# A change to a kernel

A Trainium2 kernel in raw Bass. Each change is traced through the code before it is run; then its result is given, and at the end why.

## The inputs

From the reference program:

~~~python
kernel_name = 'mk_gps_d4_gnn_r16_3df359'
~~~

The reference program's inputs, by name, type and shape:

~~~text
x: float32 [512, 768]
src: int32 [16384]
dst: int32 [16384]
L0_gnn_W1: float32 [768, 6144]
L0_gnn_a_src1: float32 [8, 768]
L0_gnn_a_dst1: float32 [8, 768]
L0_gnn_b1: float32 [6144]
L0_gnn_W2: float32 [6144, 768]
L0_gnn_a_src2: float32 [1, 768]
L0_gnn_a_dst2: float32 [1, 768]
L0_gnn_b2: float32 [768]
L0_mix_ln1_g: float32 [768]
L0_mix_ln1_b: float32 [768]
L0_mix_qkv_w: float32 [768, 2304]
L0_mix_qkv_b: float32 [2304]
L0_mix_w_orf: float32 [12, 64, 384]
L0_mix_proj_w: float32 [768, 768]
L0_mix_proj_b: float32 [768]
L0_mix_ln2_g: float32 [768]
L0_mix_ln2_b: float32 [768]
L0_mix_fc1_w: float32 [768, 3072]
L0_mix_fc1_b: float32 [3072]
L0_mix_fc2_w: float32 [3072, 768]
L0_mix_fc2_b: float32 [768]
L0_ffn_input_ids: int32 [1, 128]
L0_ffn_gate_w: float32 [768, 8]
L0_ffn_gate_bias: float32 [8]
L0_ffn_w1: float32 [8, 768, 192]
L0_ffn_w2: float32 [8, 192, 768]
L0_ffn_w3: float32 [8, 768, 192]
L0_ffn_w1s: float32 [768, 192]
L0_ffn_w2s: float32 [192, 768]
L0_ffn_w3s: float32 [768, 192]
L1_gnn_W1: float32 [768, 768]
L1_gnn_a_src1: float32 [8, 96]
L1_gnn_a_dst1: float32 [8, 96]
L1_gnn_b1: float32 [768]
L1_gnn_W2: float32 [768, 768]
L1_gnn_a_src2: float32 [1, 768]
L1_gnn_a_dst2: float32 [1, 768]
L1_gnn_b2: float32 [768]
L1_mix_ln_gamma: float32 [768]
L1_mix_ln_beta: float32 [768]
L1_mix_w_qkv: float32 [2304, 768]
L1_mix_w_proj: float32 [768, 768]
L1_mix_b_proj: float32 [768]
L1_ffn_fc1_w: float32 [192, 768]
L1_ffn_fc1_b: float32 [192]
L1_ffn_fc2_w: float32 [768, 192]
L1_ffn_fc2_b: float32 [768]
L1_ffn_gate_pair: float32 [6, 2, 768]
L1_ffn_atom_in_w: float32 [5, 192, 768]
L1_ffn_atom_in_b: float32 [5, 192]
L1_ffn_atom_out_w: float32 [5, 768, 192]
L1_ffn_atom_out_b: float32 [5, 768]
L1_ffn_balance_bias: float32 [6, 2]
L2_gnn_W: float32 [768, 768]
L2_gnn_b: float32 [768]
L2_mix_Wq: float32 [768, 768]
L2_mix_bq: float32 [768]
L2_mix_Wk: float32 [768, 768]
L2_mix_bk: float32 [768]
L2_mix_Wv: float32 [768, 768]
L2_mix_bv: float32 [768]
L2_mix_Wo: float32 [768, 768]
L2_mix_bo: float32 [768]
L2_ffn_shared_gate: float32 [768, 1536]
L2_ffn_shared_up: float32 [768, 1536]
L2_ffn_shared_down: float32 [1536, 768]
L2_ffn_routed_gate: float32 [3, 768, 1536]
L2_ffn_routed_up: float32 [3, 768, 1536]
L2_ffn_routed_down: float32 [3, 1536, 768]
L2_ffn_router_w: float32 [768, 3]
L2_ffn_routing_bias: float32 [3]
L3_gnn_W: float32 [768, 768]
L3_gnn_b: float32 [768]
L3_mix_qkv_w: float32 [768, 2304]
L3_mix_qkv_b: float32 [2304]
L3_mix_proj_w: float32 [768, 768]
L3_mix_proj_b: float32 [768]
L3_mix_fc1_w: float32 [768, 3072]
L3_mix_fc1_b: float32 [3072]
L3_mix_fc2_w: float32 [3072, 768]
L3_mix_fc2_b: float32 [768]
L3_mix_ln1_w: float32 [768]
L3_mix_ln1_b: float32 [768]
L3_mix_ln2_w: float32 [768]
L3_mix_ln2_b: float32 [768]
L3_ffn_router_w: float32 [768, 8]
L3_ffn_w1: float32 [8, 768, 192]
L3_ffn_b1: float32 [8, 192]
L3_ffn_w2: float32 [8, 192, 768]
L3_ffn_b2: float32 [8, 768]
~~~

## The kernel

This version passes the check below. Parts that the changes do not touch are left out, as marked.

~~~python
from contextlib import ExitStack, contextmanager
import concourse.bass as bass
import numpy as np
from concourse import mybir
F32 = mybir.dt.float32
F32R = mybir.dt.float32r
BF16 = mybir.dt.bfloat16
I32 = mybir.dt.int32
I16 = mybir.dt.int16
ALU = mybir.AluOpType
ACT = mybir.ActivationFunctionType
AX_X = mybir.AxisListType.X
P = 128
N = 512
D = 768
KC = D // P
NT = N // P
EDGES = 16384
EC = EDGES // P
HEADS = 12
HD = D // HEADS
# ... lines 22 to 25 left out
NCLS = 6
# ... lines 27 to 44 left out
NSMALL = 32
ROW_L0, ROW_L0B, ROW_L1, ROW_L1B, ROW_KV0, ROW_KV1, ROW_KV2, ROW_KV3, NROWS = 0, 8, 9, 10, 11, 12, 13, 14, 15
V_GATE, V_ROUTE, V_BAL, NVEC = 0, 8, 12, 24
TURNS = dict(mix0=3 + 1 + 8, gnn0=16, ffn0=7, mix1=4, gnn1=2, ffn1=4, gnn2=1, mix2=4, ffn2=24, mix3=4, gnn3=1, mlp3=8, ffn3=6)
WHOLE = ("ffn1", "ffn3")
class Side:
# ... lines 51 to 53 left out
    def due(self, sem, k=1):
        n = self.seen[sem.name] = self.seen.get(sem.name, 0) + k
        return n if self.i is None else self.i * self.per.get(sem.name, 0) + n
    def coming(self, sem):
        n = self.seen.get(sem.name, 0) + 1
        return n if self.i is None else self.i * self.per.get(sem.name, 0) + n
    def step(self, ins):
        ins.then_inc(self.own, 1)
        self.eng.wait_ge(self.own, self.due(self.own))
    @contextmanager
    def loop(self, what, n):
        key = f"{what}/{self.name}"
        self.per = self.events.get(key, {})
        before, held = dict(self.seen), dict(self.pending)
        with self.eng.Fori(0, n) as i:
            self.i = i
            yield i
            self.i = None
        per = {s: v - before.get(s, 0) for s, v in self.seen.items() if v != before.get(s, 0)}
        check_events(key, per, self.per)
        assert held == self.pending, (key, held, self.pending)
        for s, v in per.items():
            self.seen[s] += (n - 1) * v
# ... lines 77 to 83 stand in the diff
    "mlp0/pe": {"dve_to_pe": 6, "bank_free_by_dve4": 1, "bank_free_by_dve5": 1, "bank_free_by_dve0": 1, "bank_free_by_dve1": 1, "bank_free_by_dve2": 1, "bank_free_by_dve3": 1, "w_split": 12},
# ... lines 85 to 91 stand in the diff
        "bank_free_by_dve3": 1, "bank_free_by_dve4": 1, "bank_free_by_dve5": 1, "act_to_dve": 6},
    "gat0/pe": {"dve_to_pe": 13, "bank_free_by_dve4": 2, "bank_free_by_dve5": 2, "bank_free_by_dve6": 2,
        "bank_free_by_dve0": 3, "bank_free_by_dve1": 3, "bank_free_by_dve2": 2, "bank_free_by_dve3": 2,
        "w_split": 12, "bank_free_by_act3": 2, "bank_free_by_act4": 1, "bank_free_by_act5": 1,
        "bank_free_by_act0": 2, "bank_free_by_act1": 2, "bank_free_by_act2": 2},
    "gat0/act": {"dve_to_act": 17, "tile_for_act": 10, "bank_free_by_act3": 2, "bank_free_by_act4": 1,
        "bank_free_by_act5": 1, "bank_free_by_act0": 2, "bank_free_by_act1": 2, "bank_free_by_act2": 2,
        "rows_free": 1},
    "gat0/dve": {"dve_own": 16, "tile_for_dve": 16, "bank_free_by_dve0": 3, "bank_free_by_dve1": 3,
# ... lines 101 to 106 left out
    "experts0/act": {"dve_to_act": 6, "tile_for_act": 6, "bank_free_by_act0": 1, "bank_free_by_act1": 1,
        "bank_free_by_act2": 1, "bank_free_by_act3": 1, "bank_free_by_act4": 1, "bank_free_by_act5": 1},
    "experts0/dve": {"tile_for_dve": 18, "bank_free_by_dve0": 2, "bank_free_by_dve1": 2, "bank_free_by_dve2": 2,
# ... lines 110 to 117 left out
    "attention1/act": {"dve_to_act": 6, "tile_for_act": 2, "bank_free_by_act3": 1, "bank_free_by_act0": 1},
    "gat1/act": {"tile_for_act": 4, "bank_free_by_act2": 1, "bank_free_by_act3": 1, "bank_free_by_act4": 1,
        "bank_free_by_act5": 1},
    "attention1/dve": {"dve_own": 2, "tile_for_dve": 10, "bank_free_by_dve0": 1, "bank_free_by_dve1": 2,
        "bank_free_by_dve2": 1, "bank_free_by_dve3": 1, "bank_free_by_dve4": 2, "bank_free_by_dve5": 1,
        "act_to_dve": 8, "bank_free_by_dve6": 1, "bank_free_by_dve7": 1},
    "gat1/dve": {"dve_own": 22, "tile_for_dve": 4, "bank_free_by_dve0": 1, "bank_free_by_dve1": 1, "act_to_dve": 8,
# ... lines 125 to 136 left out
    "attention2/act": {"dve_to_act": 6, "tile_for_act": 2, "bank_free_by_act3": 1, "bank_free_by_act0": 1},
    "experts2/act": {"dve_to_act": 6, "tile_for_act": 6, "bank_free_by_act3": 1, "bank_free_by_act4": 1,
        "bank_free_by_act5": 1, "bank_free_by_act0": 1, "bank_free_by_act1": 1, "bank_free_by_act2": 1},
    "attention3/act": {"dve_to_act": 6, "tile_for_act": 2, "bank_free_by_act3": 1, "bank_free_by_act0": 1},
# ... lines 141 to 144 left out
    "experts2/dve": {"tile_for_dve": 13, "bank_free_by_dve0": 2, "bank_free_by_dve1": 2, "bank_free_by_dve2": 2,
        "bank_free_by_dve3": 2, "bank_free_by_dve4": 2, "bank_free_by_dve5": 2, "act_to_dve": 6,
        "bank_free_by_dve6": 1},
# ... lines 148 to 150 left out
    "mlp3/dve": {"tile_for_dve": 6, "bank_free_by_dve0": 1, "bank_free_by_dve1": 1, "bank_free_by_dve2": 1,
        "bank_free_by_dve3": 1, "bank_free_by_dve4": 1, "bank_free_by_dve5": 1, "act_to_dve": 6},
}
def build(nc, t, out, only=None, LOOP_EVENTS={}):
# ... lines 155 to 163 left out
    with ctx:
        def sb(name, shape, dt=F32, where=ctx):
            return where.enter_context(nc.sbuf_tensor(name, shape, dt))
        def sem(name):
            return ctx.enter_context(nc.semaphore(name))
# ... lines 169 to 171 left out
        x = sb("x", [P, KC, N])
        acc = sb("acc", [P, KC, N])
        scr = sb("scr", [P, KC, N])
        aux = sb("aux", [P, 4, N])
        with ExitStack() as s:
            A, B, H = ((sb(f"{n}_hi", [P, KC, N], F32R, s), sb(f"{n}_lo", [P, KC, N], F32R, s)) for n in "ABH")
        exp_02, head_f, exp_1 = ((sb(f"{n}_0", [P, KC, N]), sb(f"{n}_1", [P, KC, N])) for n in ("exp_02", "head_f", "exp_1"))
        row = sb("row", [P, N])
        rows = sb("rows", [P, 2, D])
        cols = sb("cols", [P, NCOL])
        small = sb("small", [P, KC, NSMALL])
        small_hi = sb("small_hi", [P, KC, NSMALL], F32R)
        small_lo = sb("small_lo", [P, KC, NSMALL], F32R)
        vecs = sb("vecs", [P, NVEC])
        counts = sb("counts", [P, NT, N], I16)
        no_edge = sb("no_edge", [P, NT, N], BF16)
        junk = sb("junk", [1, 16])
        ident = sb("ident", [P, P])
        ones = sb("ones", [P, P])
# ... lines 191 to 194 left out
        with ExitStack() as s:
            e_hi = sb("e_hi", [P, NT, N], F32R, s)
            e_lo = sb("e_lo", [P, NT, N], F32R, s)
        with ExitStack() as s:
            edge_w = [sb(f"edge_w{u}", [P, NT, N], F32, s) for u in range(2)]
        with ExitStack() as s:
            iota = sb("iota", [P, N], I16, s)
            src_i = sb("src_i", [P, EC], I32, s)
# ... lines 203 to 209 stand in the diff
            orf = sb("orf", [P, 4, ORF], F32, s)
            k_feat = sb("k_feat", [P, NT, ORF], F32, s)
        with ExitStack() as s:
            k_n = sb("k_n", [P, 2, NT, P], F32, s)
            v_n = sb("v_n", [P, 2, NT, P + 2], F32, s)
            q_t = sb("q_t", [P, 2, N], F32, s)
# ... lines 216 to 218 left out
        with ExitStack() as s:
            gate_s = sb("gate_s", [P, 12, NT, 8], F32, s)
            comb_n = sb("comb_n", [P, NT, 16], F32, s)
            with ExitStack() as s2:
                comb_t = sb("comb_t", [16, N], F32, s2)
# ... lines 224 to 231 left out
        ps = ctx.enter_context(nc.psum_tensor("ps", [P, 8, N], F32))
        scr_n = scr[:, :, :].rearrange("p k n -> p (k n)").rearrange("p (m d) -> p m d", m=NT)
        hidden = exp_1[0]
        head_n = [v[:, :, :].rearrange("p k n -> p (k n)")[:, 0:2 * GAT * C2].rearrange(
# ... lines 236 to 241 stand in the diff
        raw_used = sem("raw_used")
        tile_for = {"act": sem("tile_for_act"), "dve": sem("tile_for_dve")}
        bank_free = {r: [sem(f"bank_free_by_{r}{b}") for b in range(8)] for r in ("act", "dve")}
        act_to_dve, act_to_pe = sem("act_to_dve"), sem("act_to_pe")
        dve_to_act, dve_to_pe = sem("dve_to_act"), sem("dve_to_pe")
        rows_free, orf_free = sem("rows_free"), sem("orf_free")
# ... lines 248 to 254 stand in the diff
                sp.dma_start(raw[:, b // 3, b % 3], t["stream"][bass.ds(n * 6 + b, 1)].rearrange(
                    "o p (k c) -> (o p) k c", k=KC)).then_inc(raw_in[b], 16)
            for b in range(6):
                load(0, b)
            freed = raw_used if stretches[0][2] else w_split
            for n, (first, count, whole, before) in enumerate(stretches):
# ... lines 261 to 270 left out
        def _(pool):
            pool.memset(ident[:, :], 0.0).then_inc(pool_done, 1)
            pool.wait_ge(pool_done, 1)
            pool.affine_select(out=ident[:, :], in_=ident[:, :], compare_op=ALU.not_equal, fill=1.0, base=0,
                               pattern=[[-1, P]], channel_multiplier=1).then_inc(setup_done, 1)
            pool.iota(iota[:, :], pattern=[[1, N]], base=0, channel_multiplier=0).then_inc(setup_done, 1)
            pool.memset(ones[:, :], 1.0).then_inc(setup_done, 1)
# ... lines 278 to 284 stand in the diff
                    pool.wait_ge(w_used, n * 6 + (b - 5))
                pool.tensor_scalar(w_hi[:, b // 3, b % 3], raw[:, b // 3, b % 3], 1.0, 1.0, ALU.mult, ALU.mult)\
                    .then_inc(w_high, 1)
                pool.wait_ge(w_high, n * 6 + (b + 1))
                pool.tensor_tensor(w_lo[:, b // 3, b % 3], raw[:, b // 3, b % 3], w_hi[:, b // 3, b % 3], ALU.subtract)\
                    .then_inc(w_split, 1)
            pool.wait_ge(setup_done, n_setup)
# ... lines 292 to 297 left out
        def _(pe):
            S = Side(pe, "pe", None, LOOP_EVENTS)
            S.pending = {}
            def use(b):
                if S.pending.get(b):
                    reader = S.pending.pop(b)
                    pe.wait_ge(bank_free[reader][b], S.due(bank_free[reader][b]))
            def done(mm, b, reader):
                mm.then_inc(tile_for[reader], 1)
                S.pending[b] = reader
# ... lines 308 to 310 left out
            def blocks_used(n=1, last=True):
# ... lines 312 to 314 left out
                pe.matmul(ps[0:2, 7, 0:2], ones_b[:, :], ones_b[:, :], start=True, stop=True,
                          skip_group_check=True).then_inc(w_used, n)
            def whole_block(turn, b):
                pe.wait_ge(raw_in[b], turn * 16 + 16)
            def whole_block_used():
                pe.matmul(ps[0:2, 7, 0:2], ones_b[:, :], ones_b[:, :], start=True, stop=True,
                          skip_group_check=True).then_inc(raw_used, 1)
            def first_turn(p):
                return sum(TURNS[q] for q in parts[:parts.index(p)])
            def mm3(o, wh, wl, xh, xl, first, last):
                mm = pe.matmul(o, wh, xh, start=first, stop=False, skip_group_check=True)
# ... lines 326 to 338 left out
            def chunks_due():
                return [S.due(dve_to_pe) for k in range(KC)]
# ... lines 341 to 359 left out
            def turn_n(X, reader, mid=None, since=None, last=True):
# ... lines 361 to 375 left out
                for g in range(1 if since else 0, 2):
                    blocks(3)
                    for m in range(NT):
# ... lines 379 to 385 left out
                        done(mm3_, b, reader)
# ... lines 387 to 389 left out
            def graph_t(reader):
                hn = [B[h][:, :, :].rearrange("p k n -> p (k n)").rearrange("p (m d) -> p m d", m=NT) for h in range(2)]
                for j in range(KC):
# ... lines 393 to 396 left out
                    done(mm, j, reader)
            def norm(since=None):
                use(6)
                for j in range(KC):
                    if since:
                        pe.wait_ge(dve_to_pe, since[j])
                    elif j in S.pending:
                        pe.wait_ge(bank_free["dve"][j], S.seen.get(bank_free["dve"][j].name, 0) + 1)
                    mm = pe.matmul(ps[:, 6], ones[:, :], norm_src[0][:, j], start=j == 0, stop=j == KC - 1,
                                   skip_group_check=True)
                done(mm, 6, "dve")
                use(7)
                for j in range(KC):
                    pe.wait_ge(act_to_pe, S.due(act_to_pe))
                    mm = pe.matmul(ps[:, 7], ones[:, :], aux[:, j % 4], start=j == 0, stop=j == KC - 1,
                                   skip_group_check=True)
                    if j < 2:
                        mm.then_inc(tile_for["act"], 1)
                done(mm, 7, "dve")
                normed[:] = chunks_due()
# ... lines 417 to 422 stand in the diff
                use(b)
                done(pe.matmul(ps[:, b], ones[:, :], aux[:, :, block * P:block * P + P], start=True, stop=True), b, reader)
            def gat_rows(g):
                if g == 0:
                    bcast(6, "dve")
# ... lines 428 to 430 left out
            def gat_den():
                use(6)
                for m in range(NT):
                    pe.wait_ge(dve_to_pe, S.due(dve_to_pe))
                    pe.matmul(ps[:, 6], ones_r[:, :], e_hi[:, m], start=m == 0, stop=False, skip_group_check=True)
                    mm = pe.matmul(ps[:, 6], ones_r[:, :], e_lo[:, m], start=False, stop=m == NT - 1,
                                   skip_group_check=True)
                done(mm, 6, "dve")
            def linear_attention(X, what):
                with S.loop(what, 3) as i:
                    for g in range(2):
                        blocks(2)
                        for m in range(NT):
# ... lines 444 to 448 left out
                            for k in range(KC):
                                if g == m == 0:
                                    pe.wait_ge(dve_to_pe, normed[k])
                                mm = mm3(o, X[0][:, k, c], X[1][:, k, c], w_hi[:, g, 0:2, k], w_lo[:, g, 0:2, k],
                                         k == 0, k == KC - 1)
                            if m % 2 == 1:
                                done(mm, b, "dve")
# ... lines 456 to 459 left out
                    for g in range(2):
                        pe.wait_ge(dve_to_pe, S.due(dve_to_pe))
                        use(6 + g)
                        for m in range(NT):
                            mm = pe.matmul(ps[:, 6 + g, 0:P + 2], k_n[:, g, m], v_n[:, g, m], start=m == 0, stop=m == NT - 1,
                                           skip_group_check=True)
                        done(mm, 6 + g, "dve")
                    for g in range(2):
                        pe.wait_ge(bank_free["dve"][6 + g], S.coming(bank_free["dve"][6 + g]))
# ... lines 469 to 475 left out
            def performer(X, what):
                for b in range(3, 8):
                    use(b)
                with S.loop(what, 3) as i:
                    for g in range(2):
# ... lines 481 to 495 left out
                        for h in range(2):
                            w = orf[:, 2 * g + h]
                            pe.wait_ge(act_to_pe, S.due(act_to_pe))
# ... lines 499 to 520 left out
                            for r in range(3):
                                mm = pe.matmul(ps[:, h], ktv[:, r], scr[:, 3 + r], start=r == 0, stop=r == 2,
                                               skip_group_check=True)
# ... lines 524 to 533 left out
            def router_n(X, c0, n):
                use(6)
                for m in range(NT):
                    for k in range(KC):
                        if m == 0:
                            pe.wait_ge(dve_to_pe, normed[k])
# ... lines 540 to 543 left out
            def combine_rows():
# ... lines 545 to 548 left out
                done(mm, 6, "dve")
            def experts(X, what, n, per_chunk):
                with S.loop(what, n) as i:
                    turn_t(X, "act", normed, last=False)
                    pe.wait_ge(dve_to_pe, S.due(dve_to_pe))
                    if not per_chunk:
                        use(6)
                        done(pe.matmul(ps[:, 6], sel_now[:, 0:P], comb_t[:, :], start=True, stop=True), 6, "dve")
                    for g in range(2):
                        for j in range(3):
# ... lines 559 to 561 left out
                            if per_chunk:
                                use(6)
                                done(pe.matmul(ps[:, 6], sel_now[:, f * P:f * P + P], comb_t[:, :], start=True, stop=True),
                                     6, "dve")
                            blocks_used(1, False)
                    turn_t(H, "dve", chunks_due())
            def transposes(src, reader, dst_tile_free=True):
                for j in range(KC):
# ... lines 570 to 572 left out
                    done(mm, j, reader)
            def degrees():
                pe.wait_ge(dve_to_pe, S.due(dve_to_pe))
                use(6)
                for m in range(NT):
                    mm = pe.matmul(ps[:, 6], ones[:, :], aux[:, m], start=m == 0, stop=m == NT - 1, skip_group_check=True)
                done(mm, 6, "dve")
            def to_nodes(src):
                for g in range(2):
                    for m in range(NT):
                        b = (4 * g + m) % 6
                        use(b)
                        for c in range(3):
                            mm = pe.transpose(ps[:, b, c * P:c * P + P], src[:, 3 * g + c, m * P:m * P + P], ident[:, :])
# ... lines 587 to 603 stand in the diff
            for m in range(NT):
                use(4 + m % 2)
                for k in range(NT):
                    mm = pe.transpose(ps[:, 4 + m % 2, k * P:k * P + P], aux[:, k, m * P:m * P + P], ident[:, :])
                done(mm, 4 + m % 2, "dve")
            def unpend():
                for b in list(S.pending):
                    use(b)
            def part(p):
                return p in parts
            def norm_of(src, since=None):
# ... lines 615 to 622 stand in the diff
                gelu_mlp(B, "mlp0")
            if part("gnn0"):
                turn_n(A, "act", since=normed)
                gat_rows(0)
                gat_rows(1)
# ... lines 628 to 630 left out
                with S.loop("gat0", GAT - 1) as i:
                    head = chunks_due()
                    turn_n(A, "act", last=False)
# ... lines 634 to 638 left out
                turn_n(H, "dve", since=chunks_due())
# ... lines 640 to 643 left out
            if part("ffn0"):
                norm_of(x)
                router_n(A, R0, 8)
                combine_rows()
                experts(A, "experts0", 2, True)
                for j in range(2):
                    blocks()
                    tile_t(j, 0, j, A, "act")
                    blocks_used(1, False)
                pe.wait_ge(dve_to_pe, S.due(dve_to_pe))
                for j in range(2):
                    blocks()
                    tile_t(j, (2 + j) // 3, (2 + j) % 3, A, "dve")
                    use(6)
                    done(pe.matmul(ps[:, 6], sel_now[:, j * P:j * P + P], comb_t[:, :], start=True, stop=True), 6, "dve")
# ... lines 659 to 702 left out
            if part("ffn1"):
# ... lines 704 to 711 left out
                for n in range(2):
                    for f in range(KC):
# ... lines 714 to 717 left out
                        for k in range(KC):
                            if q == 0:
                                pe.wait_ge(dve_to_pe, normed[k])
# ... lines 721 to 725 left out
                for n in range(2):
                    for f in range(KC):
                        whole_block(turn + 2 + n, f)
                        if n == 0:
                            use(f)
                            for k in range(2):
                                if f == 0:
                                    pe.wait_ge(act_to_pe, S.due(act_to_pe))
                                mm = pe.matmul(ps[:, f], raw[:, f // 3, f % 3, k], scr[:, k], start=k == 0, stop=k == 1,
                                               skip_group_check=True)
# ... lines 736 to 771 left out
            if part("ffn3"):
# ... lines 773 to 792 left out
                for n in range(3):
                    for f in range(KC):
                        q = 6 * n + f
                        whole_block(turn + n, f)
                        if q < 16:
                            use(f)
                            c = slice(64 * (q // 2), 64 * (q // 2) + 64)
                            for k in range(KC):
                                if q == 0:
                                    pe.wait_ge(act_to_pe, S.due(act_to_pe))
# ... lines 803 to 806 left out
                for n in range(3):
                    if n == 0:
                        pe.wait_ge(act_to_pe, S.due(act_to_pe))
                    for f in range(KC):
                        whole_block(turn + 3 + n, f)
                        use(f)
                        for e in range(3 * n, min(3 * n + 3, 8)):
                            for h in range(2):
                                k, q = 2 * (e - 3 * n) + h, 2 * e + h
                                mm = pe.matmul(ps[:, f, e * 64:e * 64 + 64], raw[:, f // 3, f % 3, k],
                                               hidden[:, q // 8, q % 8 * 64:q % 8 * 64 + 64], start=h == 0, stop=h == 1,
                                               skip_group_check=True)
# ... lines 819 to 826 left out
                pe.wait_ge(act_to_pe, S.due(act_to_pe))
# ... lines 828 to 831 left out
        def _(act):
# ... lines 833 to 835 left out
            def freed(ins, b):
                ins.then_inc(bank_free["act"][b], 1)
                act.wait_ge(bank_free["act"][b], S.due(bank_free["act"][b]))
            def mark(sem):
                marks[0] = (marks[0] + 1) % 7
                act.activation(junk[:, marks[0]:marks[0] + 1], ones[0:1, 0:1], ACT.Copy).then_inc(sem, 1)
# ... lines 842 to 848 left out
            def col(name, n=0):
                c = COL[name] + n
                return cols[:, c:c + 1] if isinstance(c, int) else cols[:, bass.ds(c, 1)]
# ... lines 852 to 854 left out
            def norm(src, dst, X, beta=None):
                for j in range(KC):
# ... lines 857 to 859 left out
                    act.activation(aux[:, j % 4], scr[:, j], ACT.Square).then_inc(act_to_pe, 1)
                act.wait_ge(dve_to_act, S.due(dve_to_act))
                act.activation(row[:, :], row[:, :], ACT.Sqrt).then_inc(act_to_dve, 1)
# ... lines 863 to 867 left out
            def norm_twice(beta):
                for j in range(KC):
                    act.wait_ge(dve_to_act, S.due(dve_to_act))
                    if j >= 4:
                        act.wait_ge(tile_for["act"], S.due(tile_for["act"]))
                    act.activation(aux[:, j % 4], scr[:, j], ACT.Square).then_inc(act_to_pe, 1)
                act.wait_ge(dve_to_act, S.due(dve_to_act))
                act.activation(aux[:, 0], aux[:, 0], ACT.Sqrt).then_inc(act_to_dve, 1)
                act.wait_ge(dve_to_act, S.due(dve_to_act))
                act.activation(row[:, :], row[:, :], ACT.Sqrt).then_inc(act_to_dve, 1)
                for j in range(KC):
                    act.wait_ge(dve_to_act, S.due(dve_to_act))
                    act.activation(B[0][:, j], acc[:, j], ACT.Identity, bias=col(beta, j)).then_inc(act_to_dve, 1)
                for j in range(KC):
                    act.wait_ge(dve_to_act, S.due(dve_to_act))
                    act.activation(A[0][:, j], acc[:, j], ACT.Identity).then_inc(act_to_dve, 1)
# ... lines 884 to 928 left out
            def performer(what):
                with S.loop(what, 3) as i:
# ... lines 931 to 933 left out
                    for g in range(2):
                        act.wait_ge(dve_to_act, S.due(dve_to_act))
                        for h in range(2):
# ... lines 937 to 940 left out
                            act.activation(k2[HD:P, :], scr[r, 1], ACT.Square).then_inc(act_to_pe, 1)
# ... lines 942 to 948 left out
            def linear_attention(what, bq):
                with S.loop(what, 3) as i:
                    for g in range(2):
# ... lines 952 to 956 left out
                        b = col(bq, i * 2 + g)
# ... lines 958 to 961 left out
                    for g in range(2):
                        high(H[0][:, bass.ds(2 * i + g, 1)].rearrange("p o n -> p (o n)"), aux[:, 2 + g])
            def gelu_mlp(what, bias, func):
                with S.loop(what, 4) as i:
                    for j in range(KC):
                        act.wait_ge(tile_for["act"], S.due(tile_for["act"]))
                        S.step(act.activation(ps[:, j], ps[:, j], func, bias=col(bias, i * KC + j)))
                        act.copy(H[0][:, j], ps[:, j]).then_inc(act_to_dve, 1)
            def experts(what, n):
                with S.loop(what, n) as i:
# ... lines 972 to 983 left out
            act.dma_start(x[:, :, :], t["x"]).then_inc(loaded, 16)
            act.dma_start(cols[:, :], t["cols"]).then_inc(loaded, 16)
            act.dma_start(small[:, :, :], t["small"]).then_inc(loaded, 16)
            act.dma_start(vecs[:, :], t["vecs"].partition_broadcast(P)).then_inc(loaded, 16)
            act.wait_ge(loaded, 64)
            act.wait_ge(setup_done, n_setup)
            S.step(act.copy(small_hi[:, :, :], small[:, :, :]))
            mark(act_to_dve)
            norm_twice("L0_mix_ln1_b")
            if "mix0" in parts:
                load_rows(ROW_KV0)
                performer("performer")
                norm(acc, scr, B, "L0_mix_ln2_b")
                gelu_mlp("mlp0", "L0_mix_fc1_b", ACT.Gelu_apprx_tanh)
            if "gnn0" in parts:
                load_rows(0)
                features_n()
                edge_weights()
                head_output(lambda j: col("L0_gnn_b1", j))
                with S.loop("gat0", GAT - 1) as i:
# ... lines 1004 to 1007 left out
                    head_output(lambda j: col("L0_gnn_b1", i * KC + KC + j))
                load_rows(ROW_L0B)
                act.wait_ge(dve_to_act, S.due(dve_to_act))
                an = acc[:, :, :].rearrange("p k n -> p (k n)").rearrange("p (m d) -> p m d", m=NT)
                bn = B[0][:, :, :].rearrange("p k n -> p (k n)").rearrange("p (m d) -> p m d", m=NT)
# ... lines 1013 to 1015 left out
            if "ffn0" in parts:
                norm(x, acc, A)
# ... lines 1018 to 1027 left out
            norm_twice("L1_mix_ln_beta")
# ... lines 1029 to 1031 left out
            if "gnn1" in parts:
# ... lines 1033 to 1041 left out
                with S.loop("gat1", GAT // 2) as i:
                    for u in range(2):
# ... lines 1044 to 1049 left out
                        e1.then_inc(bank_free["act"][2 + 2 * u], 1)
                        freed(e2, 3 + 2 * u)
                        act.wait_ge(bank_free["act"][2 + 2 * u], S.due(bank_free["act"][2 + 2 * u]))
# ... lines 1053 to 1075 left out
            def gcn():
                act.wait_ge(dve_to_act, S.due(dve_to_act))
                act.activation(row[:, :], row[:, :], ACT.Sqrt).then_inc(act_to_dve, 1)
# ... lines 1079 to 1104 left out
            if "ffn3" in parts:
# ... lines 1106 to 1127 left out
                for n in range(3):
                    for f in range(KC):
                        act.wait_ge(tile_for["act"], S.due(tile_for["act"]))
                        for e in range(3 * n, min(3 * n + 3, 8)):
                            c = slice(e * 64, e * 64 + 64)
                            ins = act.activation(scr[:, f, c], ps[:, f, c], ACT.Gelu_apprx_tanh, bias=col("L3_ffn_b2", e * KC + f))
# ... lines 1134 to 1143 left out
        def _(dve):
            S = Side(dve, "dve", dve_own, LOOP_EVENTS)
            A_hi, A_lo = A
            eps_inv = 1.0 / D
            marks = [0]
            def freed(ins, b):
                ins.then_inc(bank_free["dve"][b], 1)
                dve.wait_ge(bank_free["dve"][b], S.due(bank_free["dve"][b]))
            def mark(sem):
                marks[0] = (marks[0] + 1) % 7
                dve.memset(junk[:, 8 + marks[0]:9 + marks[0]], 0.0).then_inc(sem, 1)
            def col(name, n=0):
                c = COL[name] + n
                return cols[:, c:c + 1] if isinstance(c, int) else cols[:, bass.ds(c, 1)]
            def low(X, j, v, beta=None):
                dve.wait_ge(act_to_dve, S.due(act_to_dve))
                if beta:
                    dve.scalar_tensor_tensor(out=X[1][:, j], in0=v, scalar=col(beta, j), in1=X[0][:, j], op0=ALU.add,
                                             op1=ALU.subtract).then_inc(dve_to_pe, 1)
                    return
                dve.tensor_tensor(X[1][:, j], v, X[0][:, j], ALU.subtract).then_inc(dve_to_pe, 1)
            def norm(src, dst, X, eps, gamma=None, beta=None):
# ... lines 1166 to 1170 left out
                dve.wait_ge(bank_free["dve"][6], S.due(bank_free["dve"][6]))
# ... lines 1172 to 1175 left out
                S.step(dve.reciprocal(row[:, :], row[:, :]))
                for j in range(KC):
                    if gamma:
                        y = dve.scalar_tensor_tensor(out=dst[:, j], in0=scr[:, j], scalar=col(gamma, j), in1=row[:, :],
                                                     op0=ALU.mult, op1=ALU.mult)
                    else:
                        y = dve.tensor_tensor(dst[:, j], scr[:, j], row[:, :], ALU.mult)
                    y.then_inc(dve_to_act if X else dve_to_pe, 1)
                    if X and j >= 1:
                        low(X, j - 1, dst[:, j - 1], beta)
                if X:
                    low(X, KC - 1, dst[:, KC - 1], beta)
                else:
                    S.step(dve.memset(junk[:, 14:15], 0.0))
            def norm_twice(src, eps, eps_2, gamma, beta):
                row_2 = aux[:, 0]
                dve.wait_ge(tile_for["dve"], S.due(tile_for["dve"]))
                for j in range(KC):
                    dve.scalar_tensor_tensor(out=scr[:, j], in0=ps[:, 6], scalar=-eps_inv, in1=src[:, j], op0=ALU.mult,
                                             op1=ALU.add).then_inc(dve_to_act, 1)
                mark(bank_free["dve"][6])
                dve.wait_ge(bank_free["dve"][6], S.due(bank_free["dve"][6]))
                dve.wait_ge(tile_for["dve"], S.due(tile_for["dve"]))
                S.step(dve.tensor_scalar(row_2, ps[:, 7], (1.0 + eps_2) * eps_inv, eps * eps_2, ALU.mult, ALU.add))
                mark(dve_to_act)
                freed(dve.tensor_scalar(row[:, :], ps[:, 7], eps_inv, eps, ALU.mult, ALU.add), 7)
                mark(dve_to_act)
                dve.wait_ge(act_to_dve, S.due(act_to_dve))
                S.step(dve.reciprocal(row_2, row_2))
                for j in range(KC):
                    dve.scalar_tensor_tensor(out=acc[:, j], in0=scr[:, j], scalar=col(gamma, j), in1=row_2, op0=ALU.mult,
                                             op1=ALU.mult).then_inc(dve_to_act, 1)
                    if j == 0:
                        dve.wait_ge(act_to_dve, S.due(act_to_dve))
                    else:
                        low(B, j - 1, acc[:, j - 1], beta)
                low(B, KC - 1, acc[:, KC - 1], beta)
                S.step(dve.reciprocal(row[:, :], row[:, :]))
                for j in range(KC):
                    dve.tensor_tensor(acc[:, j], scr[:, j], row[:, :], ALU.mult).then_inc(dve_to_act, 1)
# ... lines 1216 to 1221 stand in the diff
            flat = aux[:, :, :].rearrange("p a n -> p (a n)")
            def features_n():
                for g in range(2):
                    for m in range(NT):
                        c = slice(384 * g, 384 * g + 384)
                        dve.wait_ge(act_to_dve, S.due(act_to_dve))
                        ins = dve.tensor_tensor(bn[1][:, m, c], sn[:, m, c], bn[0][:, m, c], ALU.subtract)
                return ins
# ... lines 1230 to 1244 left out
            def target_rows(u=0, spare=aux):
# ... lines 1246 to 1248 left out
                for m in range(NT):
                    ins = dve.tensor_tensor_reduce(spare[:, m], ps[:, 6 + u], no_edge[:, m], 1.0, -3e38, ALU.add, ALU.max,
                                                   most[:, m:m + 1])
                freed(ins, 6 + u)
# ... lines 1253 to 1255 left out
                dve.tensor_tensor(row_1, tgt, top, ALU.subtract)
                S.step(dve.scalar_tensor_tensor(out=row_02, in0=tgt, scalar=0.2, in1=top, op0=ALU.mult, op1=ALU.subtract))
                for r, v in enumerate((row_1, row_02)):
                    diagonals(v, 2 * u + r)
            def edge_weights():
                def low_e(m):
                    dve.tensor_tensor(e_lo[:, m], scr[:, m], e_hi[:, m], ALU.subtract).then_inc(dve_to_pe, 1)
# ... lines 1263 to 1278 left out
            def head_output(from_psum=False):
                for s in range(KC + 2):
# ... lines 1281 to 1290 left out
                    if s >= 2:
                        j = s - 2
                        dve.wait_ge(act_to_dve, S.due(act_to_dve))
                        dve.scalar_tensor_tensor(out=H[1][:, j], in0=scr[:, j], scalar=-1.0, in1=H[0][:, j], op0=ALU.add,
                                                 op1=ALU.subtract).then_inc(dve_to_pe, 1)
# ... lines 1296 to 1301 left out
            def add_t(dst, bias=None):
                for j in range(KC):
                    dve.wait_ge(tile_for["dve"], S.due(tile_for["dve"]))
                    if bias:
                        ins = dve.scalar_tensor_tensor(out=dst[:, j], in0=ps[:, j], scalar=col(bias, j), in1=dst[:, j],
                                                       op0=ALU.add, op1=ALU.add)
                    else:
                        ins = dve.tensor_tensor(dst[:, j], ps[:, j], dst[:, j], ALU.add)
# ... lines 1310 to 1316 left out
            def performer(what):
# ... lines 1318 to 1321 left out
                with S.loop(what, 3) as i:
                    for g in range(2):
# ... lines 1324 to 1329 left out
                        for m in range(NT):
                            ins = dve.tensor_tensor(vh[:, m, :, 0:HD],
# ... lines 1332 to 1336 left out
                        for h in range(2):
                            dve.wait_ge(tile_for["dve"], S.due(tile_for["dve"]))
                            for r in range(3):
                                dve.tensor_copy(aux[:, 2, r * P:r * P + HD], ps[:, 7, r * 68:r * 68 + HD])
                                ins = dve.tensor_scalar(aux[:, 2, r * P + HD:r * P + P], ones[:, 0:HD],
# ... lines 1342 to 1350 left out
                        dve.tensor_tensor(H[1][:, f].rearrange("p o n -> p (o n)"), aux[:, 3],
                                          H[0][:, f].rearrange("p o n -> p (o n)"), ALU.subtract).then_inc(dve_to_pe, 1)
                mark(rows_free)
            def linear_attention(what, eps):
# ... lines 1355 to 1360 left out
                with S.loop(what, 3) as i:
                    for g in range(2):
                        c = bass.ds(i * 256 + g * P, P)
                        for half in range(2):
                            b = 3 * g + 1 + half
                            dve.wait_ge(tile_for["dve"], S.due(tile_for["dve"]))
                            for m in range(2):
                                o = m * 256
                                dve.tensor_tensor(aux[:, half, m * P:m * P + P], ps[:, b, o:o + P], rows[:, 0, c], ALU.add)
                                ins = dve.tensor_tensor(v_n[:, g, 2 * half + m, 0:P], ps[:, b, o + P:o + 2 * P],
# ... lines 1371 to 1393 left out
                    for g in range(2):
                        dve.wait_ge(act_to_dve, S.due(act_to_dve))
                        f = bass.ds(2 * i + g, 1)
                        dve.tensor_tensor(H[1][:, f].rearrange("p o n -> p (o n)"), aux[:, 2 + g],
                                          H[0][:, f].rearrange("p o n -> p (o n)"), ALU.subtract).then_inc(dve_to_pe, 1)
                mark(rows_free)
            def gelu_mlp(what, bias):
                for j in range(KC):
                    ins = dve.scalar_tensor_tensor(out=x[:, j], in0=acc[:, j], scalar=col(bias, j), in1=x[:, j],
# ... lines 1403 to 1408 left out
            def experts(what, n, limit, per_chunk, periods):
                with S.loop(what, n) as i:
                    dve.tensor_copy(sel_now[:, :], sel[:, bass.ds(i * D, D)]).then_inc(dve_to_pe, 1) if per_chunk else \
                        dve.tensor_copy(sel_now[:, 0:P], sel[:, bass.ds(i * P, P)]).then_inc(dve_to_pe, 1)
# ... lines 1413 to 1415 left out
                    for j in range(KC):
                        if per_chunk:
                            clamped(j, j, limit)
                        else:
                            dve.wait_ge(tile_for["dve"], S.due(tile_for["dve"]))
                            freed(dve.tensor_tensor(scr[:, j], scr[:, j], ps[:, j], ALU.mult), j)
                            dve.tensor_tensor(scr[:, j], scr[:, j], row[:, :], ALU.mult).then_inc(dve_to_act, 1)
# ... lines 1423 to 1433 left out
            def best(src, eq, mask):
                S.step(dve.tensor_reduce(nv[:, 8], src, AX_X, ALU.max))
                S.step(dve.tensor_tensor(eq, src, nv[:, 8, :].unsqueeze(2).to_broadcast(list(src.shape)), ALU.is_equal))
# ... lines 1437 to 1439 left out
                S.step(dve.tensor_tensor(mask, eq,
                                         nv[:, 8, :].unsqueeze(2).to_broadcast(list(src.shape)), ALU.is_equal))
            def numbers():
# ... lines 1443 to 1446 left out
                ins = dve.memset(comb_n[:, :, 8:9], 1.0)
                S.step(ins)
# ... lines 1449 to 1451 left out
            def combine(n, score, rank):
# ... lines 1453 to 1460 left out
                S.step(dve.reciprocal(nv[:, 9], nv[:, 9]))
                dve.tensor_tensor(comb_n[:, :, 0:n], two, nv[:, 9, :].unsqueeze(2).to_broadcast([P, NT, n]), ALU.mult)\
                   .then_inc(dve_to_pe, 1)
                dve.wait_ge(tile_for["dve"], S.due(tile_for["dve"]))
                freed(dve.tensor_copy(comb_t[:, :], ps[0:16, 6]), 6)
                dve.wait_ge(sel_in, S.due(sel_in, 16))
            dve.wait_ge(edges_in, 32)
# ... lines 1468 to 1480 stand in the diff
                dve.tensor_copy(counts[:, m], aux[:, m]).then_inc(dve_to_pe, 1)
# ... lines 1482 to 1491 stand in the diff
                norm(acc, scr, B, 1e-5, "L0_mix_ln2_g", "L0_mix_ln2_b")
                gelu_mlp("mlp0", "L0_mix_fc2_b")
            if "gnn0" in parts:
                S.step(dve.memset(acc[:, :, :], 0.0))
# ... lines 1496 to 1501 left out
                with S.loop("gat0", GAT - 1) as i:
# ... lines 1503 to 1516 left out
                for m in range(NT):
                    dve.wait_ge(act_to_dve, S.due(act_to_dve))
                    dve.tensor_tensor(bn[1][:, m], accn[:, m], bn[0][:, m], ALU.subtract)
# ... lines 1520 to 1523 left out
            if "ffn0" in parts:
                norm(x, acc, A, 1e-5)
# ... lines 1526 to 1535 left out
                for m in range(NT):
                    ins = dve.tensor_tensor(gate_s[:, 10, m], gate_s[:, 6, m], vecs[:, V_GATE:V_GATE + 8], ALU.add)
# ... lines 1538 to 1550 left out
            if "gnn1" in parts:
# ... lines 1552 to 1567 left out
                with S.loop("gat1", GAT // 2) as i:
# ... lines 1569 to 1586 left out
                    for u in range(2):
# ... lines 1588 to 1592 left out
                        for m in range(NT):
                            ins = dve.tensor_scalar(accn[:, m, bass.ds((i * 2 + u) * C1, C1)], o[:, m, 0:C1],
# ... lines 1595 to 1605 left out
            if "ffn1" in parts:
                norm(x, acc, None, 1e-5)
                g3 = small[:, :, GP:GP + 12]
                for k in range(KC):
# ... lines 1610 to 1614 left out
                    ins = dve.tensor_tensor(o[:, 24:30], xk, xk, ALU.mult)
                ins.then_inc(dve_to_pe, 1)
# ... lines 1617 to 1644 left out
                for n in range(NCLS):
                    for r in range(2):
                        of, to = PAIRS[n][r], PAIRS[n][1 - r]
                        ins = dve.tensor_scalar(wei[:, to, :, n:n + 1], hid[:, of, :, n:n + 1], w[:, n, r:r + 1], None, ALU.mult)
                ins.then_inc(dve_to_pe, 1)
# ... lines 1650 to 1654 left out
                for r, o in enumerate((0, 48, 96)):
                    ins = dve.tensor_tensor(x[:, :, 0:NCLS], x[:, :, 0:NCLS],
# ... lines 1657 to 1692 left out
            if "ffn2" in parts:
# ... lines 1694 to 1696 left out
                for m in range(NT):
                    ins = dve.tensor_tensor(gate_s[:, 1, m, 0:3], gate_s[:, 0, m, 0:3], vecs[:, V_ROUTE:V_ROUTE + 3], ALU.add)
                ins.then_inc(dve_to_act, 1)
# ... lines 1700 to 1857 left out
def lay_out(v, parts):
    def t_layout(a):
        return a.reshape(KC, P, -1).transpose(1, 0, 2)
    small = np.zeros((D, NSMALL), np.float32)
# ... lines 1862 to 1906 left out
~~~

## The check

Each version is built for the chip and then run in the instruction-level simulator with its race detector on. The run must end, and the outputs must be finite and agree with the reference within bounds. A version can fail by a data race, a semaphore race, a deadlock, NaN or inf, wrong values, a read of memory that it has not written, or a refusal by the build. The simulator fills memory that was never written with NaN and refuses most reads of bytes that still belong to an earlier tile.

## Change 1, to the kernel above

~~~diff
--- before.py
+++ after.py
@@ -77,7 +77,6 @@
 def check_events(key, found, stated):
     assert found == stated, f"{key}: one iteration waits for {found}"
 LOOP_EVENTS = {
-    "edges/pe": {"dve_to_pe": 2},
     "performer/pe": {"dve_to_pe": 4, "act_to_pe": 4, "bank_free_by_dve7": 4, "w_split": 6, "bank_free_by_dve0": 4,
         "bank_free_by_dve1": 4, "bank_free_by_dve2": 2, "bank_free_by_act3": 8, "bank_free_by_act4": 8,
         "bank_free_by_act5": 8, "bank_free_by_act6": 4},
@@ -85,7 +84,6 @@
     "performer/act": {"dve_to_act": 4, "tile_for_act": 28, "orf_in": 16, "bank_free_by_act3": 8,
         "bank_free_by_act4": 8, "bank_free_by_act5": 8, "bank_free_by_act6": 4},
     "mlp0/act": {"tile_for_act": 6, "act_own": 6},
-    "edges/dve": {"tile_for_dve": 2},
     "performer/dve": {"dve_own": 8, "tile_for_dve": 14, "bank_free_by_dve0": 4, "bank_free_by_dve1": 4,
         "bank_free_by_dve2": 2, "act_to_dve": 2, "bank_free_by_dve7": 4},
     "mlp0/dve": {"tile_for_dve": 6, "bank_free_by_dve0": 1, "bank_free_by_dve1": 1, "bank_free_by_dve2": 1,
@@ -203,7 +201,7 @@
             dst_i = sb("dst_i", [P, EC], I32, s)
             src_f = sb("src_f", [P, EC], F32, s)
             dst_f = sb("dst_f", [P, EC], F32, s)
-            hot = sb("hot", [P, 2, 2, N], BF16, s)
+            hot = sb("hot", [P, 4, 2, N], BF16, s)
         with ExitStack() as s:
             q2 = sb("q2", [P, N], F32, s)
             k2 = sb("k2", [P, N], F32, s)
@@ -236,6 +234,7 @@
             "p (m h c) -> p m h c", m=2, h=GAT) for v in head_f]
         loaded, edges_in, rows_in, orf_in, sel_in = (sem(n) for n in ("loaded", "edges_in", "rows_in", "orf_in", "sel_in"))
         setup_done = sem("setup_done")
+        hot_made, hot_used = sem("hot_made"), sem("hot_used")
         pool_done = sem("pool_done")
         raw_in = [sem(f"raw_in{b}") for b in range(6)]
         w_high, w_split, w_used = sem("w_high"), sem("w_split"), sem("w_used")
@@ -248,7 +247,7 @@
         act_own, dve_own = sem("act_own"), sem("dve_own")
         stored = sem("stored")
         block = ctx.enter_context(nc.Block())
-        n_setup = 7
+        n_setup = 6
         @block.sync
         def _(sp):
             def load(n, b):
@@ -278,7 +277,6 @@
             pool.memset(ones_r[:, :].bitcast(F32), 1.0).then_inc(setup_done, 1)
             pool.memset(ones_b[:, :], 1.0).then_inc(setup_done, 1)
             pool.memset(nv[:, :, :], 0.0).then_inc(setup_done, 1)
-            pool.memset(hot[:, :, :, :], 0.0).then_inc(setup_done, 1)
             def split(turn, n, b):
                 pool.wait_ge(raw_in[b], turn * 16 + 16)
                 if n > 0:
@@ -417,6 +415,26 @@
             def norm_twice():
                 norm()
                 return chunks_due()
+            def first_norm(e):
+                if e == 10:
+                    pe.wait_ge(loaded, 64)
+                    use(6)
+                if 10 <= e < 10 + KC:
+                    mm = pe.matmul(ps[:, 6], ones[:, :], x[:, e - 10], start=e == 10, stop=e == 9 + KC, skip_group_check=True)
+                    if e == 9 + KC:
+                        done(mm, 6, "dve")
+                j = (e - 22) // 2
+                if e % 2 == 0 and 0 <= j < KC:
+                    if j == 0:
+                        use(7)
+                    pe.wait_ge(act_to_pe, S.due(act_to_pe))
+                    mm = pe.matmul(ps[:, 7], ones[:, :], aux[:, j % 4], start=j == 0, stop=j == KC - 1, skip_group_check=True)
+                    if j < 2:
+                        mm.then_inc(tile_for["act"], 1)
+                    if j == KC - 1:
+                        done(mm, 7, "dve")
+                        normed[:] = chunks_due()
+                        chunks_due()
             norm_src, normed = [x], [0] * KC
             def bcast(b, reader, block=0):
                 pe.wait_ge(dve_to_pe, S.due(dve_to_pe))
@@ -587,17 +605,13 @@
                         done(mm, b, "act")
                         S.pending[b] = "dve"
             pe.wait_ge(setup_done, n_setup)
-            for m in range(NT):
-                mm = pe.matmul(ps[:, m], hot[:, 1, 0, 0:P], hot[:, 1, 0, :], start=True, stop=False, skip_group_check=True)
-                if m >= 2:
-                    mm.then_inc(tile_for["dve"], 1)
-            with S.loop("edges", EC // 2) as i:
-                for c in range(2):
-                    pe.wait_ge(dve_to_pe, S.due(dve_to_pe))
-                    for m in range(NT):
-                        mm = pe.matmul(ps[:, m], hot[:, c, 0, m * P:m * P + P], hot[:, c, 1, :], start=False, stop=False,
-                                       skip_group_check=True)
-                    mm.then_inc(tile_for["dve"], 1)
+            for e in range(EC):
+                pe.wait_ge(hot_made, e + 1)
+                for m in range(NT):
+                    mm = pe.matmul(ps[:, m], hot[:, e % 4, 0, m * P:m * P + P], hot[:, e % 4, 1, :], start=e == 0,
+                                   stop=e == EC - 1, skip_group_check=True)
+                mm.then_inc(hot_used, 1)
+                first_norm(e)
             for m in range(NT):
                 S.pending[m] = "dve"
             pe.wait_ge(dve_to_pe, S.due(dve_to_pe, NT))
@@ -615,8 +629,6 @@
                 norm_src[0] = src
                 norm(since)
             ran = lambda p: p in parts
-            pe.wait_ge(loaded, 64)
-            norm_twice()
             if part("mix0"):
                 turn_t(H, "dve", performer(B, "performer"))
                 norm_of(acc)
@@ -1216,6 +1228,47 @@
                     if j >= 1:
                         low(A, j - 1, acc[:, j - 1])
                 low(A, KC - 1, acc[:, KC - 1])
+            def first_norm(e):
+                row_2, eps = aux[:, 0], 1e-5
+                if e == 12:
+                    dve.wait_ge(loaded, 64)
+                    dve.wait_ge(act_to_dve, S.due(act_to_dve))
+                    S.step(dve.tensor_tensor(small_lo[:, :, :], small[:, :, :], small_hi[:, :, :], ALU.subtract))
+                if e == 18:
+                    dve.wait_ge(tile_for["dve"], S.due(tile_for["dve"]))
+                j = (e - 18) // 2
+                if e % 2 == 0 and 0 <= j < KC:
+                    dve.scalar_tensor_tensor(out=scr[:, j], in0=ps[:, 6], scalar=-eps_inv, in1=x[:, j], op0=ALU.mult,
+                                             op1=ALU.add).then_inc(dve_to_act, 1)
+                    if j == KC - 1:
+                        mark(bank_free["dve"][6])
+                        dve.wait_ge(bank_free["dve"][6], S.due(bank_free["dve"][6]))
+                if e == 38:
+                    dve.wait_ge(tile_for["dve"], S.due(tile_for["dve"]))
+                    S.step(dve.tensor_scalar(row_2, ps[:, 7], (1.0 + eps) * eps_inv, eps * eps, ALU.mult, ALU.add))
+                    mark(dve_to_act)
+                if e == 39:
+                    freed(dve.tensor_scalar(row[:, :], ps[:, 7], eps_inv, eps, ALU.mult, ALU.add), 7)
+                    mark(dve_to_act)
+                if e == 46:
+                    dve.wait_ge(act_to_dve, S.due(act_to_dve))
+                    S.step(dve.reciprocal(row_2, row_2))
+                    dve.wait_ge(act_to_dve, S.due(act_to_dve))
+                j = (e - 50) // 3
+                if e % 3 == 2 and 0 <= j < KC:
+                    dve.scalar_tensor_tensor(out=acc[:, j], in0=scr[:, j], scalar=col("L0_mix_ln1_g", j), in1=row_2,
+                                             op0=ALU.mult, op1=ALU.mult).then_inc(dve_to_act, 1)
+                j = (e - 52) // 3
+                if e % 3 == 1 and 0 <= j < KC:
+                    low(B, j, acc[:, j], "L0_mix_ln1_b")
+                if e == 72:
+                    S.step(dve.reciprocal(row[:, :], row[:, :]))
+                j = (e - 76) // 3
+                if e % 3 == 1 and 0 <= j < KC:
+                    dve.tensor_tensor(acc[:, j], scr[:, j], row[:, :], ALU.mult).then_inc(dve_to_act, 1)
+                j = (e - 78) // 3
+                if e % 3 == 0 and 0 <= j < KC:
+                    low(A, j, acc[:, j])
             sn = scr[:, :, :].rearrange("p k n -> p (k n)").rearrange("p (m d) -> p m d", m=NT)
             accn = acc[:, :, :].rearrange("p k n -> p (k n)").rearrange("p (m d) -> p m d", m=NT)
             bn = [B[h][:, :, :].rearrange("p k n -> p (k n)").rearrange("p (m d) -> p m d", m=NT) for h in range(2)]
@@ -1468,13 +1521,14 @@
             dve.wait_ge(setup_done, n_setup)
             dve.tensor_copy(src_f[:, :], src_i[:, :])
             S.step(dve.tensor_copy(dst_f[:, :], dst_i[:, :]))
-            with S.loop("edges", EC // 2) as i:
-                for c in range(2):
-                    dve.wait_ge(tile_for["dve"], S.due(tile_for["dve"]))
-                    for r, f in enumerate((src_f, dst_f)):
-                        ins = dve.tensor_scalar(hot[:, c, r], iota[:, :], f[:, bass.ds(i * 2 + c, 1)], None, ALU.is_equal)
-                    ins.then_inc(dve_to_pe, 1)
-            dve.wait_ge(tile_for["dve"], S.due(tile_for["dve"], 2))
+            for e in range(EC):
+                if e >= 4:
+                    dve.wait_ge(hot_used, e - 3)
+                for r, f in enumerate((src_f, dst_f)):
+                    ins = dve.tensor_scalar(hot[:, e % 4, r], iota[:, :], f[:, e:e + 1], None, ALU.is_equal)
+                ins.then_inc(hot_made, 1)
+                first_norm(e)
+            dve.wait_ge(hot_used, EC)
             for m in range(NT):
                 dve.tensor_copy(aux[:, m], ps[:, m]).then_inc(bank_free["dve"][m], 1)
                 dve.wait_ge(bank_free["dve"][m], S.due(bank_free["dve"][m]))
@@ -1482,10 +1536,6 @@
             for m in range(NT):
                 dve.wait_ge(tile_for["dve"], S.due(tile_for["dve"]))
                 freed(dve.tensor_scalar(no_edge[:, m], ps[:, 4 + m % 2], 0.0, NO_EDGE, ALU.is_equal, ALU.mult), 4 + m % 2)
-            dve.wait_ge(loaded, 64)
-            dve.wait_ge(act_to_dve, S.due(act_to_dve))
-            S.step(dve.tensor_tensor(small_lo[:, :, :], small[:, :, :], small_hi[:, :, :], ALU.subtract))
-            norm_twice(x, 1e-5, 1e-5, "L0_mix_ln1_g", "L0_mix_ln1_b")
             if "mix0" in parts:
                 performer("performer")
                 add_t(acc, "L0_mix_proj_b")
~~~

### Trace

1. The diff in order.
 - LOOP_EVENTS loses "edges/pe" and "edges/dve".
 - `hot` grows from [P,2,2,N] to [P,4,2,N] BF16, that is from 4 KiB to 8 KiB per partition.
 - `hot_made` and `hot_used` are new semaphores.
 - `n_setup` goes from 7 to 6, and the Pool memset of `hot` goes.
 - PE gains `first_norm(e)` (banks 6 and 7, `x`, `aux`, `act_to_pe`, `tile_for`).
 - The PE edge loop is unrolled over 128 chunks with `start=e == 0` on banks 0-3, and the zero matmuls go.
 - PE's later wait on `loaded` and its `norm_twice()` call go.
 - DVE gains `first_norm(e)` (`scr`, `aux[:, 0]`, `row`, `acc`, A, B, `small_lo`), and its edge loop is unrolled.
 - DVE's later norm block goes. No act line is altered.

2. Setup count. The printed increments are affine_select, iota, ones, ones_r, ones_b and nv, which makes 6. The first memset uses `pool_done`. This agrees with `n_setup = 6`. Could `hot` be read unwritten without its memset? The zero matmuls that read slot 1 are gone, and every slot is fully written by two `tensor_scalar` ops (r = 0, 1; N columns) before `hot_made` rises. That is closed by `pe.wait_ge(hot_made, e + 1)`.

3. Ring of four slots. DVE fills slots 0-3 for e=0..3 without waiting. At e=4 it waits `hot_used >= 1`, which PE raises on the fourth matmul of e=0. At e=64 it waits for 61, so chunk 60, the last user of slot 0, is done. At e=127 it waits for 124, chunk 123, slot 3. PE matmuls complete in program order according to the Trainium skill's TensorE page, so the increment on m=3 covers m=0..2. Each semaphore has one incrementing engine and steps of one.

4. Accumulation. At e=0 `start=True` on banks 0-3 clears each bank's bits and overwrites. Later chunks use start False and add. Banks 6 and 7 are other zero regions. DVE reads banks 0-3 after `dve.wait_ge(hot_used, EC)`, so no partial sum is read.

5. PE norm against DVE norm: is there a circular wait? PE sums `x` into bank 6 at e=10..15, and `done` raises `tile_for["dve"]` to 1. DVE waits for it at e=18, having needed only `hot_used >= 15`, that is chunk 14. PE at e=15 needs `hot_made` 16, and DVE has already made 19. DVE writes scr at e=18,20,..,28. Act squares these, and PE consumes them at e=22,24,..,32. PE at e=22 needs `hot_made` 23, which comes after DVE's e=18 work. Act's j=4 and 5 wait for `tile_for["act"]`, raised by PE at e=22 and 24. DVE at e=38 waits for the second tile, from PE e=32, with 39 chunks already made. No cycle appears.

6. Counts. Act's norm_twice consumes 6+1+1+6+6 = 20 `dve_to_act`. DVE gives 6 at e=18..28, marks at 38 and 39, 6 at e=50,53,..,65, and 6 at e=76,..,91, which is 20. `act_to_dve` on DVE: one at e=12, two at e=46, six low(B) at e=52..67, six low(A) at e=78..93, which is 15. Act gives mark 1, two Sqrt, 6 and 6, which is 15. `dve_to_pe` reaches 12 before the counts copies. PE's two `chunks_due()` calls reserve 12 before `S.due(dve_to_pe, NT)`. The order matches.

7. Shared buffers inside the norm. Is `acc[j]` rewritten while act reads it? The rewrite at e=76+3j follows low(B, j) at e=52+3j, which waits for act's read. `aux[:, 0]` is rewritten at e=38 after `tile_for["dve"]` shows the bank 7 sum done, so PE has finished reading. The counts copies into `aux` come after e=127, when row_2 is dead. Bank 6 is marked free at e=28, and its next PE writer goes through `use(6)`. These close.

8. What the old order provided to act. Previously DVE began norm_twice only after the edge loop, the counts copies and the `no_edge` work, so act's last A activation implied that `hot` was dead. Now act's last wait in norm_twice is met by DVE at e=91. Chunks 92..127 still write and read `hot`, since DVE may be at most four chunks ahead of PE. Act then runs `load_rows(ROW_KV0)` and `performer("performer")`.

9. Which memory does performer's act side touch first? `hot` is in an ExitStack closed just before the stack holding q2, k2, orf and k_feat. Closing frees the bytes, so the stacks share a base. Offsets: iota 0-1 KiB; src_i, dst_i, src_f and dst_f 1-3 KiB; hot 3-11 KiB. In the next stack q2 is 0-2, k2 2-4, and `orf` starts at 4 KiB. So `orf` lies over `hot` slot 0 (3-5 KiB) and what follows. Its size is 16·ORF bytes; ORF is left out, but any value overlaps slot 0.

10. Is the load of `orf` ordered behind the edges? "performer/act" states `"orf_in": 16` per trip, and no PE or DVE entry shown waits on it, so act takes the transfer in. The issuing lines (931-933) are left out. The semaphore `orf_free` exists but is in no performer entry, so any wait on it is outside the counted ones; a protection for reuse would be satisfied on trip 0. The counted act waits for a DVE or PE event stand later: `act.wait_ge(dve_to_act, S.due(dve_to_act))` is inside `for g in range(2)`, after those three lines. If the load is at the head of the trip, nothing printed holds it until `hot_used` reaches 128. The DMA would then write `hot` bytes that DVE writes and PE reads for chunks 92..127. The k2 activations do stay behind a DVE event, so only the DMA escapes.

11. The remaining early act work, `load_rows`, goes to `rows`, which has its own allocation and no edge-phase user printed. `hot` growing to 11 KiB stays under the 16 KiB of e_hi and e_lo in the same overlaid area, so no space is lost.

12. Weighing. The ring, counts, banks and norm buffers hold. The change lets act leave norm_twice about 36 chunks before the edge buffers die, and the next DMA act waits for lands in `orf`, which shares bytes with `hot`. The issuing lines are unseen, so some doubt remains. The forecast is an unordered DMA write against DVE writes and PE reads of `hot`, reported as a data race before any wrong count would show.

Verdict before the run: it fails with a data race (chance of passing: 27 in 100).

### Result

The version failed with a data race.

~~~text
RaceCondition: Single-core race (core 0)
WRITE(orf) without proper synchronization with prior op READ(hot) which is PE instruction #376, but this WRITE is only synchronized with PE instructions through #364. The current op is SDMA packets on HWDGE queue of Activation (qActDynamicHW) engines 0,1,2,3,4,5,6,7,8,9,10,11,12,13,14,15 (#7 on engine 0).
Prior Instruction I-3343 :  PE Matmult out=[dt.float32@ps_set+1536:[[4096, 128], [1, 512]]] in=[dt.bfloat16@hot_set+2560:[[4096, 128], [1, 512]], dt.bfloat16@hot_set+2432:[[4096, 128], [1, 128]]] start_tensor_calc=False stop_tensor_calc=False tile_size=(128, 128) tile_position=(0, 0)  update:S[hot_used]++1
Current Instruction I-10363 : ACT DMACopy out=[dt.float32@orf_set:[[1536, 64], [1, 1536]], R64[Activation_bcreg0_lo:Activation_bcreg0_hi]] in=[dt.float32@orf_dram_set:R[Activation_tmp_10361][[1536, 64], [1, 1536]], R64[Activation_bcreg0_lo:Activation_bcreg0_hi]] queue=qActDynamicHW mode=Copy oob_is_err=True cce_op=AluOpType.bypass single_packet=False ant_dge_precooked=False  update:S[orf_in]+=16
~~~

## Trying a fix

Step 10 found it. The message's WRITE is the Activation DMA into `orf`, its unordered READ PE #376, a bank 3 matmul on `hot` slot 2. The counted wait freeing `hot` must precede act's transfer; `hot_used` at `EC` also covers the DVE writes, through `hot_made`.

~~~diff
--- before.py
+++ after.py
@@ -1003,4 +1003,5 @@
             mark(act_to_dve)
             norm_twice("L0_mix_ln1_b")
+            act.wait_ge(hot_used, EC)
             if "mix0" in parts:
                 load_rows(ROW_KV0)
~~~

Act now issues nothing after `norm_twice` until chunk 127's last matmul has completed, so `orf` and later overlays follow all reads and writes of `hot`. No deadlock should follow: PE last needs act at e=32, and DVE at e=93 needs only work act has already issued. `hot_used` reaches exactly 128, and no `Side` count or space total changes. A second overlap hidden in left-out lines is the remaining risk, and it weighs little. Chance of passing: 88 in 100.

The patched version passed the check.

The patched version passed the simulator check; it was not run on a chip. The patch cures the fault: act waits until chunk 127 has been read, so the later transfer follows every use of `hot`. It asks slightly more than `orf` needs, because `load_rows(ROW_KV0)`, which fills the separately allocated `rows`, now waits too. By the printed code the wait could stand between that call and `performer("performer")` where "mix0" is built, but the body of `load_rows` is left out. The ring and the early norm stay.

## Why change 1 failed

The rule is that a transfer into bytes another tensor still uses must be ordered after the last use of those bytes. The Trainium skill's overview says engines synchronize only through semaphores and that unsynchronized access to the same memory is a hazard. Before the change, DVE ran `norm_twice(x, ...)` after the edge loop and the `counts` copies, which protected `hot`. A chip could get corrupted `hot` values (not run).

The trace in hindsight. Steps 8 to 10 decided it. Their range "chunks 92..127" fits DVE's writes but is too narrow for PE's reads. At e=91 DVE had waited only for `hot_used` 88, so PE's reads are unordered from chunk 88 on. With four matmuls per chunk and twelve from `first_norm`, PE #364 ends chunk 87 and PE #376 ends chunk 90.

Step 10 rested on the left-out issuing lines, and step 9 on an unprinted `ORF` and a shared base. The message settles them: an Activation-queue DMA into `orf` with rows of 1536 elements, so `ORF` is 384, colliding with `hot`. The patched version passing agrees with this.

To carry over. When work is moved earlier so that an engine leaves a phase sooner, find what that engine's next DMA overwrites in overlaid memory, and count how far the last semaphore value it depends on reaches for each user of the old bytes.
